# A change to a kernel

A Trainium2 kernel in raw Bass. Each change is traced through the code before it is run; then its result is given, and at the end why.

## The inputs

The reference program's inputs, by name, type and shape:

~~~text
x: float32 [1, 512, 512]
ctx_1024: float32 [1, 8192, 512]
L0_xattn_Wq: float32 [512, 512]
L0_xattn_bq: float32 [512]
L0_xattn_Wk: float32 [512, 512]
L0_xattn_bk: float32 [512]
L0_xattn_Wv: float32 [512, 512]
L0_xattn_bv: float32 [512]
L0_xattn_Wo: float32 [512, 512]
L0_xattn_bo: float32 [512]
L0_attn_W_qkv: float32 [512, 1536]
L0_attn_qn_w: float32 [512]
L0_attn_kn_w: float32 [512]
L0_attn_W_out: float32 [512, 512]
L0_attn_b_out: float32 [512]
L0_ffn_Wr: float32 [512, 8]
L0_ffn_router_bias: float32 [8]
L0_ffn_Wg: float32 [4, 512, 256]
L0_ffn_Wu: float32 [4, 512, 256]
L0_ffn_Wd: float32 [4, 256, 512]
L0_ffn_conv_w: float32 [4, 1, 512]
L0_ffn_conv_b: float32 [512]
~~~

## The kernel

This version passes the check below. Parts that the changes do not touch are left out, as marked.

~~~python
from contextlib import ExitStack
import concourse.bass as bass
from concourse import mybir
ALU = mybir.AluOpType
ACT = mybir.ActivationFunctionType
AX = mybir.AxisListType
F32 = mybir.dt.float32
F32R = mybir.dt.float32r
P = 128
D = 512
C = D // P
T = 512
TT = T // P
KEYS = 8192
PK = 2 * P
NP = KEYS // PK
TILES = KEYS // P
SB = 16
QB = 32
TB = T // QB
NSB = TILES // SB
AHEAD = SB + 6
RING = 22
PB = 4
CNB = 3
HALF = T // 2
SCALE = float(D // 16) ** -0.5
LN_EPS = 1e-5
RMS_EPS = 1e-6
DEN_EPS = 1e-6
TOP_EPS = 1e-9
DH = 32
HG = P // DH
HW = DH + 1
VW = HG * HW
# ... lines 36 to 39 left out
LEAD = 3
RAMP = 4
SUB_LEAD = 8
PAIRED = ((NSB - 1) * SB - 2, NSB * SB - 2)
E = 8
EM = 4
HID = 256
IC = HID // P
M = EM * IC
TAPS = 4
WARM = 7
PAD = TAPS - 1
LOWEST = -3.0e38
ARENA = 184
PIECE = C * HID
PIECES = [("g", 0), ("u", 0), ("g", 1), ("u", 1), ("d", 0), ("g", 2), ("u", 2), ("d", 1), ("g", 3), ("u", 3),
          ("d", 2), ("d", 3)]
COLS = {}
NCOLS = 0
# ... lines 59 to 61 left out
ROWS = {"bo": (0, D), "kn": (D, 2 * D), "b_out": (2 * D, 3 * D), "rb": (3 * D, 3 * D + E)}
NROWS = 3 * D + E
def perceiver_block(nc, x, ctx_t, ctx_n, wq_t, wk_in, wv_in, wo_t, wqkv_in, wout_in, pieces, cols_in, rows_in, taps_in, out):
    with ExitStack() as stack:
        def sb(name, shape, dt=F32, on=stack):
            return on.enter_context(nc.sbuf_tensor(name, shape, dt))
        def sem(name):
            return stack.enter_context(nc.semaphore(name))
        bank = stack.enter_context(nc.psum_tensor("bank", [P, 8, 512], F32))
        ident = sb("ident", [P, P])
        cols = sb("cols", [P, NCOLS])
        rows = sb("rows", [P, NROWS])
# ... lines 74 to 86 left out
        def col(name, i):
            a = COLS[name] + i
            return cols[:, a:a + 1]
        def row(name):
            a, b = ROWS[name]
            return rows[:, a:b]
        def at(kib, name, shape, dt=F32):
            size = 4
            for n in shape[1:]:
                size *= n
            assert kib * 1024 + size <= ARENA * 1024
            return nc.alloc_sbuf_tensor_at(name, shape, dt, offset=base + int(kib * 1024))
        def parts(kib, name, shape):
            size = 4
            for n in shape[1:]:
                size *= n
            return at(kib, name + "_h", shape, F32R), at(kib + size / 1024, name + "_l", shape, F32R)
        xT = parts(0, "xT", [P, C, T])
# ... lines 105 to 133 left out
        def stat(n, width=1):
            return small[:, n * TT:(n + width) * TT]
# ... lines 136 to 145 left out
        w2 = {"k": parts(16, "w2_k", [P, C, D]), "out": parts(144, "w2_out", [P, C, D]),
              "q": parts(96, "w2_q", [P, C, D]), "v": parts(112, "w2_v", [P, C, D])}
# ... lines 148 to 154 left out
        ks = at(72, "ks", [P, TT, D])
        vs = at(80, "vs", [P, TT, C * HG, HW])
# ... lines 157 to 159 left out
        def late_stat(a, *dims):
            n = 1
            for d in dims:
                n *= d
            v = late[:, a:a + n]
            names = " ".join("abc"[:len(dims)])
            sizes = {"abc"[i]: dims[i] for i in range(len(dims))}
            return v.rearrange(f"p ({names}) -> p {names}", **sizes) if len(dims) > 1 else v
# ... lines 168 to 188 left out
        xn_rows = nc.dram_tensor("xn_rows", (PAD + T, D), F32, kind="Internal").ap()
# ... lines 190 to 293 left out
        v2_psum = sem("v2_psum")
# ... lines 295 to 301 left out
        kw_ready = sem("kw_ready")
        k_ready = sem("k_ready")
        v_ready = sem("v_ready")
        qrT_ready = sem("qrT_ready")
        kv_psum = sem("kv_psum")
# ... lines 307 to 334 left out
        def wait(eng, s, n):
            if isinstance(n, int) and n <= 0:
                return
            eng.wait_ge(s, n)
        def products_of(q):
            return (q + 1 + (q in PAIRED)) * C
        def exponents_at(k):
            if k == RAMP:
                return [q for q in (k + LEAD - 1, k + LEAD) if q < TILES]
            q = k + LEAD - (k < RAMP)
            return [q] if 0 <= q < TILES else []
        block = stack.enter_context(nc.Block())
        @block.sync
        def _(sp):
            def load_wv(e):
                sp.dma_start(wv_raw[:, e, :], wv_in[e]).then_inc(wv_loaded[e], 16)
            def load_wo(e):
                sp.dma_start(wo_raw[:, e, :], wo_t[e]).then_inc(wo_loaded[e], 16)
            def load_wv0(h):
                part = slice(h * HALF, (h + 1) * HALF)
                sp.dma_start(wv_raw[:, 0, part], wv_in[0][:, part]).then_inc(wv0_loaded[h], 16)
            def load_wo0(h):
                part = slice(h * HALF, (h + 1) * HALF)
                sp.dma_start(wo_raw[:, 0, part], wo_t[0][:, part]).then_inc(wo0_loaded[h], 16)
            def load_x(t):
                sp.dma_start(xs[:, t, :], x[t]).then_inc(x_loaded[t], 16)
# ... lines 361 to 373 left out
            for e in range(C):
                sp.dma_start(wq_raw[:, e, :], wq_t[e]).then_inc(wq_loaded[e], 16)
            sp.dma_start(cols[:], cols_in).then_inc(cols_loaded, 16)
            sp.dma_start(wk_raw[:], wk_in).then_inc(wk_loaded, 16)
            for b in range(2):
                sp.dma_start(raw_t[b][:], ctx_t[b]).then_inc(rawt_loaded[b], 16)
            sp.dma_start(rows[:], rows_in.partition_broadcast(P)).then_inc(rows_loaded, 16)
            for b in range(2):
                sp.dma_start(raw_n[b][:], ctx_n[b]).then_inc(rawn_loaded[b], 16)
# ... lines 383 to 403 left out
            def write_rows(t):
                sp.wait_ge(xn_ready, 2 * TT + t + 1)
                sp.dma_start(xn_rows[PAD + t * P:PAD + (t + 1) * P, :], xn[:, t, :]).then_inc(rows_written, 16)
            for n in range(2, len(PIECES)):
                sp.wait_ge(piece_ready, n - 1)
                sp.dma_start(piece_raw[n % 2][:], pieces[n]).then_inc(piece_loaded[n % 2], 16)
                if n == 8:
                    sp.wait_ge(kv_psum, C)
                    sp.dma_start(taps[:], taps_in.partition_broadcast(P)).then_inc(taps_loaded, 16)
                if n == 10:
# ... lines 414 to 434 left out
        def _(pool):
# ... lines 436 to 440 left out
            def split_wo(e):
                pool.wait_ge(wo_loaded[e], 16)
                pool.tensor_copy(wo[0][:, e, :], wo_raw[:, e, :]).then_inc(wo_high, 1)
                pool.wait_ge(wo_high, e - 1)
                pool.tensor_tensor(wo[1][:, e, :], wo_raw[:, e, :], wo[0][:, e, :].bitcast(F32), ALU.subtract).then_inc(wo_ready, 1)
# ... lines 446 to 458 left out
            a = COLS["wr"]
            wr_raw = cols[:, a:a + C * E].rearrange("p (c e) -> p c e", c=C)
            pool.tensor_copy(wr[:, :, 0, :], wr_raw).then_inc(wr_high, 1)
            pool.wait_ge(wr_high, 1)
# ... lines 463 to 465 left out
            for e in range(C):
                dst = bv_term if e else bv_wo
                if e == 0:
                    pool.wait_ge(wo0_loaded[0], 16)
                    pool.wait_ge(wo0_loaded[1], 16)
                else:
                    pool.wait_ge(bv_step, 2 * e - 1)
                pool.tensor_scalar(dst[:], wo_raw[:, e, :], col("bv", e), None, ALU.mult).then_inc(bv_step, 1)
# ... lines 474 to 483 left out
            made = 2
            for h in range(HG):
                pool.memset(kvmask[h * DH:(h + 1) * DH, h, :], 1.0).then_inc(masks_ready, 1)
                made += 1
                pool.wait_ge(masks_ready, made)
# ... lines 489 to 492 left out
            def low_w2(name, h):
                part = slice(2 * h, 2 * h + 2)
                pool.wait_ge(w2_high, 2 * W2_ORDER.index(name) + h + 1)
                pool.tensor_tensor(w2[name][1][:, part, :], w2_raw[name][:, part, :], w2[name][0][:, part, :].bitcast(F32),
                                   ALU.subtract).then_inc(w2_ready, 1)
            def split_k2(h):
                part = slice(2 * h, 2 * h + 2)
                pool.wait_ge(w2_loaded["k"], 16)
                pool.tensor_copy(w2["k"][0][:, part, :], w2_raw["k"][:, part, :]).then_inc(k2_high, 1)
                pool.wait_ge(k2_high, h + 1)
                pool.tensor_tensor(w2["k"][1][:, part, :], w2_raw["k"][:, part, :], w2["k"][0][:, part, :].bitcast(F32),
                                   ALU.subtract).then_inc(k2_ready, 1)
            for p in range(NP):
                pool.wait_ge(cnh_ready, p + 1)
                pool.tensor_tensor(cn[p % CNB][1][:], raw_n[p % 2][:], cn[p % CNB][0][:].bitcast(F32),
                                   ALU.subtract).then_inc(cnl_ready, 1)
                if p in K2_SPLIT:
                    split_k2(K2_SPLIT[p])
                if 3 <= p % (SB // 2) < 3 + C and p > SB // 2:
                    n, c = p // (SB // 2), p % (SB // 2) - 3
                    pool.wait_ge(alpha_ready, n)
                    pool.wait_ge(acc_added, (n - 1) * C + c + 1)
                    pool.tensor_tensor(acc[:, c, :], acc[:, c, :], alpha_b[:], ALU.mult).then_inc(acc_scaled, 1)
            pool.wait_ge(xl_ready, 2 * TT)
            for name in W2_LOW_ORDER:
                for h in range(2):
                    low_w2(name, h)
            pool.wait_ge(y_psum, TT)
            pool.memset(vs[:, :, :, DH:HW], 1.0).then_inc(pads_ready, 1)
            def split_piece(n):
                pool.wait_ge(piece_loaded[n % 2], 16 * (n // 2 + 1))
                pool.tensor_copy(piece[n][0][:], piece_raw[n % 2][:]).then_inc(piece_high, 1)
                pool.wait_ge(piece_high, n + 1)
                pool.tensor_tensor(piece[n][1][:], piece_raw[n % 2][:], piece[n][0][:].bitcast(F32),
                                   ALU.subtract).then_inc(piece_ready, 1)
            pool.wait_ge(y_psum, TT)
            for n in range(0, 4):
                split_piece(n)
            pool.wait_ge(xn_ready, 2 * TT)
            for t in range(TT):
                pool.tensor_tensor(xs[:, t, :], xs[:, t, :], row("b_out"), ALU.add).then_inc(bout_added, 1)
            pool.wait_ge(v2_psum, TT)
            for n in range(4, 8):
                split_piece(n)
            pool.wait_ge(la_psum, TT)
            pool.memset(tap_term[0:PAD, :], 0.0).then_inc(pads_ready, 1)
            for n in range(8, 10):
                split_piece(n)
            pool.wait_ge(z_psum, TT)
            for n in range(10, 12):
                split_piece(n)
            steps = [0]
            def conv_chain(ins):
                ins.then_inc(conv_step, 1)
                steps[0] += 1
                pool.wait_ge(conv_step, steps[0])
            pool.wait_ge(taps_loaded, 16)
            for t in range(TT):
                pool.wait_ge(xn_ready, 2 * TT + t + 1)
                if t == 1:
                    pool.wait_ge(cw_ready, 1)
                conv_chain(pool.tensor_tensor(conv[:, t, :], xn[:, t, :], taps[:, PAD, :], ALU.mult))
                conv_chain(pool.tensor_tensor(conv[:, t, :], conv[:, t, :], taps[:, TAPS, :], ALU.add))
                pool.wait_ge(shift_loaded[t % 2], 16 * PAD * (t // 2 + 1))
                for j in range(1, TAPS):
                    conv_chain(pool.tensor_tensor(tap_term[:], shifted[t % 2][:, j - 1, :], taps[:, PAD - j, :], ALU.mult))
                    ins = pool.tensor_tensor(conv[:, t, :], conv[:, t, :], tap_term[:], ALU.add)
                    if j < PAD:
                        conv_chain(ins)
                ins.then_inc(conv_ready, 1)
        def terms_with(e, t):
            return e * TT + t + 1 + 2 * min(TT, IC * (e + 1)) + (TT - 1 if e == EM - 2 else 0)
        XT_BANKS = (0, 1, 2, 3)
        Q_BANKS = (0, 1, 2, 3)
        S_BANKS = (4, 5)
        MISC = 7
        WVO_BANKS = (4, 5, 6, 7)
        Y_BANKS = (4, 5, 2, 3)
        X1_BANKS = (6, 7, 0, 1)
        K_BANKS = (4, 2, 2, 3)
        V_BANKS = (5, 3, 0, 1)
        QT_BANKS = (6, 7, 4, 5)
        KV_BANKS = (4, 5, 6, 7)
        LA_BANKS = (2, 0, 4, 6)
        HEAD_BANKS = (2, 3, 0, 1)
        X2_BANKS = (4, 5, 6, 7)
        MASKS = 2 + HG + E - 1
        def p_bank(q):
            return (6, 5)[q % 2] if q >= TILES - AHEAD + 4 else 6
        @block.scalar
        def _(act):
            def std_of(n):
                t = n % TT
                act.wait_ge(var_ready, n + 1)
                act.activation(std[:, t:t + 1], var[:, t:t + 1], ACT.Sqrt).then_inc(std_ready, 1)
            def high_xT(n, banks):
                t = n % TT
                act.wait_ge(xnT_psum, n + 1 if n < TT else n + 1 - TT)
                act.copy(xT[0][:, :, t * P:(t + 1) * P],
                         bank[:, banks[t], :].rearrange("p (c t) -> p c t", c=C)).then_inc(xh_ready, 1)
            def apply_of(n):
                t = n % TT
                act.wait_ge(shift_ready, n + 1)
                act.activation(xn[:, t, :], xs[:, t, :], ACT.Identity, bias=shift[:, t:t + 1],
                               scale=rstd[:, t:t + 1]).then_inc(xn_ready, 1)
            def high_wq(e):
                act.wait_ge(wq_loaded[e], 16)
                act.copy(wq[0][:, e, :], wq_raw[:, e, :]).then_inc(wq_high, 1)
            def high_wv(e):
                act.wait_ge(wv_loaded[e], 16)
                act.copy(wv[0][:, e, :], wv_raw[:, e, :]).then_inc(wv_high, 1)
            act.dma_start(wo_raw[:, 0, 0:HALF], wo_t[0][:, 0:HALF]).then_inc(wo0_loaded[0], 16)
            act.wait_ge(ones_ready, 1)
            act.activation(root_table[:], ones[:], ACT.Sqrt)
            def high_wv0(h):
                part = slice(h * HALF, (h + 1) * HALF)
                act.wait_ge(wv0_loaded[h], 16)
                act.copy(wv[0][:, 0, part], wv_raw[:, 0, part]).then_inc(wv0_high, 1)
            def high_wo0(h):
                part = slice(h * HALF, (h + 1) * HALF)
                act.wait_ge(wo0_loaded[h], 16)
                act.copy(wo[0][:, 0, part], wo_raw[:, 0, part]).then_inc(wo0_high, 1)
            high_wv0(0)
            high_wo0(1)
            high_wv0(1)
            high_wv(1)
            act.wait_ge(wo_loaded[1], 16)
            act.copy(wo[0][:, 1, :], wo_raw[:, 1, :]).then_inc(wo1_high, 1)
            std_of(0)
            high_wv(2)
# ... lines 623 to 637 left out
            act.wait_ge(wk_loaded, 16)
            act.copy(wk[0][:], wk_raw[:]).then_inc(wk_high, 1)
            def high_ct(p):
                act.wait_ge(rawt_loaded[p % 2], 16 * (p // 2 + 1))
                wait(act, s_done, 2 * p - 2)
                act.copy(ct[p % 2][0][:], raw_t[p % 2][:]).then_inc(cth_ready, 1)
            def high_cn(p):
                act.wait_ge(rawn_loaded[p % 2], 16 * (p // 2 + 1))
                if p >= CNB:
                    act.wait_ge(pv_done, products_of(2 * (p - CNB) + 1))
                if p == 0:
                    act.wait_ge(key_step, 2 + P // QB)
                act.copy(cn[p % CNB][0][:], raw_n[p % 2][:]).then_inc(cnh_ready, 1)
            act.wait_ge(cols_loaded, 16)
            for c in range(C):
# ... lines 653 to 657 left out
            for c in range(C):
                act.copy(wvo[0][:, c, :], bank[:, WVO_BANKS[c], :]).then_inc(wvoh_ready, 1)
            for c in range(C):
                act.wait_ge(qk_psum, c + 1)
                act.copy(qk[0][:, c, :], bank[:, Q_BANKS[c], :]).then_inc(qkh_ready, 1)
            def keep(i):
                act.wait_ge(s_done, i + 1)
                act.copy(ring[:, i % RING, :], bank[:, S_BANKS[i % 2], :]).then_inc(kept, 1)
            def exponents(q):
                act.wait_ge(sub_done, q + 1)
                if q >= PB:
                    act.wait_ge(pv_done, products_of(q - PB))
                act.activation(ph[q % PB][:], ring[:, q % RING, :], ACT.Exp, scale=SCALE).then_inc(ph_ready, 1)
                wait(act, den_done, q if p_bank(q) == p_bank(q - 1) else q - 1)
                if p_bank(q) == S_BANKS[1]:
                    act.wait_ge(max_done, TILES)
                act.activation(bank[:, p_bank(q), :], ring[:, q % RING, :], ACT.Exp, scale=SCALE).then_inc(exp_done, 1)
            def rescale(n):
                act.wait_ge(alpha_diff, n)
                act.activation(alpha_b[:], alpha_b[:], ACT.Exp, scale=SCALE).then_inc(alpha_ready, 1)
            def high_w2(name, h):
                part = slice(2 * h, 2 * h + 2)
                act.wait_ge(w2_loaded[name], 16)
                act.copy(w2[name][0][:, part, :], w2_raw[name][:, part, :]).then_inc(w2_high, 1)
            for s in range(TILES + AHEAD):
                k = s - AHEAD
# ... lines 684 to 687 left out
                if s % SB == 4 and s > 2 * SB and s // SB <= NSB:
                    rescale(s // SB - 1)
                if s < TILES:
                    keep(s)
                for q in exponents_at(k):
                    exponents(q)
                if k % 2 == 0 and 0 <= k // 2 + 2 < NP:
                    high_cn(k // 2 + 2)
                if k in W2_HIGH:
                    high_w2(*W2_HIGH[k])
            for c in range(C):
                act.wait_ge(acc_added, (NSB - 1) * C + c + 1)
                act.copy(onT[0][:, c, :], acc[:, c, :]).then_inc(xh_ready, 1)
            for h in range(2):
                high_w2("v", h)
            for h in range(2):
                high_w2("q", h)
            for t in range(TT):
                std_of(TT + t)
                if t == 1:
                    high_xT(2 * TT, X1_BANKS)
                apply_of(TT + t)
                if t == 1:
                    high_xT(2 * TT + 1, X1_BANKS)
            act.wait_ge(w2_ready, 2)
            def square_of(t):
                act.wait_ge(k2_psum, t + 1)
                wait(act, k_ssq, t)
                act.activation(square[:], bank[:, K_BANKS[t], :], ACT.Square,
                               accum_out=ssq[:, t:t + 1]).then_inc(k_ssq, 1)
                act.wait_ge(ms_ready, t + 1)
                act.activation(rms[:, t:t + 1], rms[:, t:t + 1], ACT.Sqrt).then_inc(rms_ready, 1)
            def keep_v(t):
                act.wait_ge(v2_psum, t + 1)
                act.copy(vs[:, t, :, 0:DH], bank[:, V_BANKS[t], :].rearrange("p (n k) -> p n k", k=DH)).then_inc(v_ready, 1)
            def queries(c):
                act.wait_ge(q2_psum, c + 1)
                act.activation(qrT[:, c, :], bank[:, QT_BANKS[c], :], ACT.Relu, scale=col("qn", c)).then_inc(qrT_ready, 1)
                act.activation(squares[:, c, :], bank[:, QT_BANKS[c], :], ACT.Square).then_inc(squares_ready, 1)
            square_of(0)
            keep_v(0)
            high_xT(2 * TT + 2, X1_BANKS)
            high_xT(2 * TT + 3, X1_BANKS)
            square_of(1)
            keep_v(1)
            for c in range(C):
                queries(c)
            square_of(2)
            act.wait_ge(sum_step, C + P // QB + 2)
            act.activation(rms_q, mean_sq, ACT.Sqrt).then_inc(rmsq_ready, 1)
            square_of(3)
            keep_v(2)
            keep_v(3)
            for t in range(TT - 1):
                high_xT(3 * TT + t, HEAD_BANKS)
            std_of(2 * TT)
            apply_of(2 * TT)
            high_xT(3 * TT + 3, HEAD_BANKS)
            std_of(2 * TT + 1)
            apply_of(2 * TT + 1)
            high_xT(4 * TT, X2_BANKS)
            std_of(2 * TT + 2)
            high_xT(4 * TT + 1, X2_BANKS)
            apply_of(2 * TT + 2)
            high_xT(4 * TT + 2, X2_BANKS)
            std_of(2 * TT + 3)
            apply_of(2 * TT + 3)
            high_xT(4 * TT + 3, X2_BANKS)
            def high_hid(m):
                act.wait_ge(hid_full_ready, m + 1)
                wait(act, down_psum, (m - 2) * TT)
                act.copy(hid[m % 3][0][:], hid_full[m % 2][:]).then_inc(hidh_ready, 1)
            for m in range(M):
                act.wait_ge(g_psum, m + 1)
# ... lines 762 to 765 left out
                if m == 1:
                    act.wait_ge(route_psum, 1)
                    act.copy(score_rows[:], bank[0:2 * E, 4, :]).then_inc(rows_ready, 1)
                    act.wait_ge(route_step, 1)
                    act.activation(sig[:], logits[:], ACT.Sigmoid).then_inc(sig_ready, 1)
# ... lines 771 to 777 left out
        def _(dve):
            lnc = [0]
            def ln_chain(ins):
                ins.then_inc(ln_step, 1)
                lnc[0] += 1
                dve.wait_ge(ln_step, lnc[0])
            def ln_stats(n):
                t = n % TT
                ln_chain(dve.bn_stats(stats[:, t, :], xs[:, t, :]))
                ln_chain(dve.bn_aggr(mv[:, t, :], stats[:, t, :]))
                dve.tensor_scalar(var[:, t:t + 1], mv[:, t, 1:2], LN_EPS, None, ALU.add).then_inc(var_ready, 1)
            def ln_scale(n):
                t = n % TT
                dve.wait_ge(std_ready, n + 1)
                ln_chain(dve.reciprocal(rstd[:, t:t + 1], std[:, t:t + 1]))
                dve.tensor_scalar(shift[:, t:t + 1], mv[:, t, 0:1], rstd[:, t:t + 1], -1.0, ALU.mult,
                                  ALU.mult).then_inc(shift_ready, 1)
            def low_xT(n, banks):
                t = n % TT
                dve.wait_ge(xh_ready, n + 1)
                dve.tensor_tensor(xT[1][:, :, t * P:(t + 1) * P],
                                  bank[:, banks[t], :].rearrange("p (c t) -> p c t", c=C),
                                  xT[0][:, :, t * P:(t + 1) * P].bitcast(F32), ALU.subtract).then_inc(xl_ready, 1)
            def first_stats(t):
                dve.wait_ge(x_loaded[t], 16)
                ln_stats(t)
            def low_wv(e):
                dve.wait_ge(wv_high, e)
                dve.tensor_tensor(wv[1][:, e, :], wv_raw[:, e, :], wv[0][:, e, :].bitcast(F32), ALU.subtract).then_inc(wv_ready, 1)
            def low_wv0(h):
                part = slice(h * HALF, (h + 1) * HALF)
                dve.wait_ge(wv0_high, h + 1)
                dve.tensor_tensor(wv[1][:, 0, part], wv_raw[:, 0, part], wv[0][:, 0, part].bitcast(F32),
                                  ALU.subtract).then_inc(wv0_ready, 1)
            def low_wo0(h):
                part = slice(h * HALF, (h + 1) * HALF)
                if h == 0:
                    dve.wait_ge(wo0_ready, 1)
                else:
                    dve.wait_ge(wo0_high, 1)
                dve.tensor_tensor(wo[1][:, 0, part], wo_raw[:, 0, part], wo[0][:, 0, part].bitcast(F32),
                                  ALU.subtract).then_inc(wo0_ready, 1)
            dve.wait_ge(wo0_loaded[0], 16)
            dve.tensor_copy(wo[0][:, 0, 0:HALF], wo_raw[:, 0, 0:HALF]).then_inc(wo0_ready, 1)
            low_wv0(0)
            low_wo0(0)
# ... lines 824 to 842 left out
            def low_ct(p):
                dve.wait_ge(cth_ready, p + 1)
                dve.tensor_tensor(ct[p % 2][1][:], raw_t[p % 2][:], ct[p % 2][0][:].bitcast(F32),
                                  ALU.subtract).then_inc(ctl_ready, 1)
# ... lines 847 to 865 left out
            def sum_key_terms():
                dve.wait_ge(qb_step, C)
                dve.tensor_tensor(qb[:, 0:2, :], qb[:, 0:2, :], qb[:, 2:4, :], ALU.add).then_inc(qb_step, 1)
                dve.wait_ge(qb_step, C + 1)
                dve.tensor_tensor(qb[:, 0, :], qb[:, 0, :], qb[:, 1, :], ALU.add).then_inc(qb_step, 1)
            def gather_parts(sem, count):
                for g in range(1, P // QB):
                    dve.tensor_copy(parts_max[0:QB, g, :], parts_max[g * QB:(g + 1) * QB, 0, :]).then_inc(sem, 1)
                dve.wait_ge(sem, count + P // QB - 1)
            def key_terms():
                dve.wait_ge(qb_step, C + 2)
                dve.transpose(flipped[:], qb[:, 0, :]).then_inc(key_step, 1)
                dve.wait_ge(key_step, 1)
                dve.reduce_sum(parts_max[:, 0, :], flipped[:].rearrange("p (b k) -> p b k", k=QB), AX.X).then_inc(key_step, 1)
                dve.wait_ge(key_step, 2)
                gather_parts(key_step, 2)
                dve.reduce_sum(key_bias[:], parts_max[0:QB].rearrange("p g b -> p b g"), AX.X).then_inc(key_step, 1)
            def sum_bias():
                dve.wait_ge(bv_step, 2 * C - 1)
                dve.wait_ge(key_step, 2 + P // QB)
                dve.transpose(flipped[:], bv_wo[:]).then_inc(bias_step, 1)
                dve.wait_ge(bias_step, 1)
                dve.reduce_sum(parts_max[:, 0, :], flipped[:].rearrange("p (b k) -> p b k", k=QB), AX.X).then_inc(bias_step, 1)
            def gather_bias():
                dve.wait_ge(bias_step, 2)
                gather_parts(bias_step, 2)
                dve.reduce_sum(block_max, parts_max[0:QB].rearrange("p g b -> p b g"), AX.X).then_inc(bias_step, 1)
                dve.wait_ge(bias_step, 6)
                for g in range(P // QB):
                    dve.tensor_copy(shift_q[g * QB:(g + 1) * QB, :], block_max).then_inc(bias_step, 1)
            def spread_bias():
                dve.wait_ge(bias_step, 10)
                dve.wait_ge(rows_loaded, 16)
                dve.transpose(y_bias[:].rearrange("p (b k) -> p b k", k=QB),
                              shift_q[:].unsqueeze(2).to_broadcast([P, TB, QB])).then_inc(bias_step, 1)
                dve.wait_ge(bias_step, 11)
                dve.tensor_tensor(y_bias[:], y_bias[:], row("bo"), ALU.add).then_inc(y_bias_ready, 1)
            def low_on(c):
                dve.wait_ge(xh_ready, TT + c + 1)
                dve.tensor_tensor(onT[1][:, c, :], acc[:, c, :], onT[0][:, c, :].bitcast(F32),
                                  ALU.subtract).then_inc(xl_ready, 1)
            def peak(i):
                n, first = i // SB, i % SB == 0
                dve.wait_ge(kept, i + 1)
                if first:
                    if n > 0:
                        dve.wait_ge(top_step, STEPS * (n - 1) + 1)
                    dve.tensor_copy(top[:], bank[:, S_BANKS[i % 2], :]).then_inc(max_done, 1)
                else:
                    dve.wait_ge(max_done, i)
                    dve.tensor_tensor(top[:], top[:], bank[:, S_BANKS[i % 2], :],
                                      ALU.max).then_inc(max_done, 1)
            STEPS = 8
            def flip_top(n):
                dve.wait_ge(max_done, (n + 1) * SB)
                dve.transpose(flipped[:], top[:]).then_inc(top_step, 1)
                dve.wait_ge(top_step, STEPS * n + 1)
                dve.reduce_max(parts_max[:, 0, :], flipped[:].rearrange("p (b k) -> p b k", k=QB), AX.X).then_inc(top_step, 1)
# ... lines 924 to 938 left out
            def spread_shift(n):
                dve.wait_ge(shift_ready_q, P // QB * (n + 1))
                dve.transpose(shift_b[n % 2][:].rearrange("p (b k) -> p b k", k=QB),
                              shift_q[:].unsqueeze(2).to_broadcast([P, TB, QB])).then_inc(shiftb_ready, 1)
            def shrink(n):
                dve.wait_ge(shiftb_ready, n + 1)
                wait(dve, acc_scaled, (n - 1) * C)
                dve.tensor_tensor(alpha_b[:], shift_b[(n - 1) % 2][:], shift_b[n % 2][:],
                                  ALU.subtract).then_inc(alpha_diff, 1)
            def lower_by_shift(q):
                dve.wait_ge(shiftb_ready, q // SB + 1)
                dve.wait_ge(kept, q + 1)
                dve.tensor_tensor(ring[:, q % RING, :], ring[:, q % RING, :], shift_b[q // SB % 2][:],
                                  ALU.subtract).then_inc(sub_done, 1)
            def low_p(q):
                dve.wait_ge(exp_done, q + 1)
                dve.wait_ge(ph_ready, q + 1)
                if q >= PB:
                    dve.wait_ge(pv_done, products_of(q - PB))
                dve.tensor_tensor(pl[q % PB][:], bank[:, p_bank(q), :], ph[q % PB][:].bitcast(F32),
                                  ALU.subtract).then_inc(pl_ready, 1)
            def add_den(q):
                n = q // SB
                if q == 0:
                    dve.tensor_copy(psum_keys[:], bank[:, p_bank(q), :]).then_inc(den_done, 1)
                    return
                dve.wait_ge(den_done, q)
                if q % SB == 0:
                    dve.wait_ge(alpha_ready, n)
                    dve.tensor_tensor(psum_keys[:], psum_keys[:], alpha_b[:], ALU.mult).then_inc(den_step, 1)
                    dve.wait_ge(den_step, n)
                dve.tensor_tensor(psum_keys[:], psum_keys[:], bank[:, p_bank(q), :], ALU.add).then_inc(den_done, 1)
            def add_acc(n, c):
                last = (n + 1) * SB - 1
                if last - 1 in PAIRED:
                    dve.wait_ge(pv_done, (last - 1) * C + 2 * (c + 1))
                else:
                    dve.wait_ge(pv_done, last * C + c + 1)
                if n == 0:
                    dve.tensor_copy(acc[:, c, :], bank[:, c, :]).then_inc(acc_added, 1)
                else:
                    dve.wait_ge(acc_scaled, (n - 1) * C + c + 1)
                    dve.tensor_tensor(acc[:, c, :], acc[:, c, :], bank[:, c, :], ALU.add).then_inc(acc_added, 1)
            def lowered_by(k):
                n = (k + LEAD) // SB
                if k < RAMP:
                    return k + LEAD
                if n != NSB - 2:
                    return min(k + LEAD + 1, TILES)
                twice = n * SB + 2 * (k + LEAD - n * SB) + 2
                return min((n + 1) * SB, max(k + LEAD + 1, min(k + SUB_LEAD, twice)))
# ... lines 990 to 1053 left out
            def scale_k(t):
                dve.wait_ge(k_ssq, t + 1)
                dve.tensor_scalar(rms[:, t:t + 1], ssq[:, t:t + 1], 1.0 / D, RMS_EPS, ALU.mult, ALU.add).then_inc(ms_ready, 1)
                dve.wait_ge(rms_ready, t + 1)
                dve.reciprocal(rrms[:, t:t + 1], rms[:, t:t + 1]).then_inc(rrms_ready, 1)
                dve.wait_ge(rrms_ready, t + 1)
                dve.scalar_tensor_tensor(out=ks[:, t, :], in0=bank[:, K_BANKS[t], :], scalar=rrms[:, t:t + 1],
                                         in1=row("kn"), op0=ALU.mult, op1=ALU.mult).then_inc(kw_ready, 1)
            def relu_k(t):
                dve.wait_ge(kw_ready, t + 1)
                dve.tensor_scalar(ks[:, t, :], ks[:, t, :], 0.0, None, ALU.max).then_inc(k_ready, 1)
            def add_squares(c):
                dve.wait_ge(squares_ready, c + 1)
                wait(dve, sum_step, c - 1)
                dve.tensor_tensor(squares[:, 0, :], squares[:, 0, :], squares[:, c, :], ALU.add).then_inc(sum_step, 1)
# ... lines 1069 to 1097 left out
            for c in range(C):
                dve.wait_ge(kv_psum, c + 1)
                dve.tensor_tensor(kv[:, c, :].rearrange("p (h w) -> p h w", h=HG),
                                  bank[:, KV_BANKS[c], 0:HW].unsqueeze(1).to_broadcast([P, HG, HW]), kvmask[:],
# ... lines 1102 to 1135 left out
            def route(ins):
                ins.then_inc(route_step, 1)
                rc[0] += 1
                dve.wait_ge(route_step, rc[0])
# ... lines 1140 to 1162 left out
            def experts(m):
                dve.wait_ge(silu_ready, m + 1)
                dve.wait_ge(u_psum, m + 1)
                wait(dve, hid_ready, m - 1)
                dve.tensor_tensor(hid_full[m % 2][:], act_g[m % 2][:], bank[:, 2 + m % 2, :], ALU.mult).then_inc(hid_full_ready, 1)
            def low_hid(m):
                dve.wait_ge(hidh_ready, m + 1)
                dve.tensor_tensor(hid[m % 3][1][:], hid_full[m % 2][:], hid[m % 3][0][:].bitcast(F32),
                                  ALU.subtract).then_inc(hid_ready, 1)
            terms = [0]
            last_term = [0] * TT
            def add_term(t, in0, scalar):
                wait(dve, xs_added, last_term[t])
                if scalar is None:
                    ins = dve.tensor_tensor(xs[:, t, :], xs[:, t, :], in0, ALU.add)
                else:
                    ins = dve.scalar_tensor_tensor(out=xs[:, t, :], in0=in0, scalar=scalar, in1=xs[:, t, :],
                                                   op0=ALU.mult, op1=ALU.add)
                ins.then_inc(xs_added, 1)
                terms[0] += 1
                last_term[t] = terms[0]
            def add_expert(e):
                for t in range(TT):
                    dve.wait_ge(down_psum, (e * IC + IC - 1) * TT + t + 1)
                    add_term(t, bank[:, 4 + t, :], cw[:, t, e:e + 1])
            def add_conv(t):
                dve.wait_ge(conv_ready, t + 1)
                add_term(t, conv[:, t, :], None)
# ... lines 1191 to 1215 left out
        def _(pe):
            def transpose_tile(src, t, dst):
                for c in range(C):
                    ins = pe.transpose(bank[:, dst, c * P:(c + 1) * P], src[:, t, c * P:(c + 1) * P], ident[:])
                return ins
            def project(dst, lhs, rhs, starts=True, stops=True, cols=slice(0, 512), rows=slice(0, P)):
                n = len(lhs)
                for c in range(n):
                    (a_h, a_l), (b_h, b_l) = lhs[c], rhs[c]
                    for k, (a, b) in enumerate(((a_h, b_h), (a_h, b_l), (a_l, b_h))):
                        ins = pe.matmul(bank[rows, dst, cols], a, b, start=(starts and c == 0 and k == 0),
                                        stop=(stops and c == n - 1 and k == 2))
                return ins
            def cut(w, c, a, b):
                return w[0][:, c, a:b], w[1][:, c, a:b]
            def warm(products):
                some = ones[:].to_broadcast([P, P])
                for n in range(products):
                    pe.matmul(bank[:, 3, 0:P], some, some, start=True, stop=True)
            pe.wait_ge(ones_ready, 1)
            warm(WARM)
            def transpose_x(t):
                pe.wait_ge(xn_ready, t + 1)
                transpose_tile(xn, t, XT_BANKS[t]).then_inc(xnT_psum, 1)
            def first_part(c, h, k):
                a = wv[(0, 1, 0)[k]][:, 0, c * P:(c + 1) * P]
                b = wo[(0, 0, 1)[k]][:, 0, h * HALF:(h + 1) * HALF]
                pe.matmul(bank[:, WVO_BANKS[c], h * HALF:(h + 1) * HALF], a, b, start=(h == 0 and k == 0),
                          stop=False)
# ... lines 1245 to 1261 left out
            def fold_pass(e, k):
                for c in range(C):
                    a = wv[(0, 0, 1)[k]][:, e, c * P:(c + 1) * P]
                    ins = pe.matmul(bank[:, WVO_BANKS[c], :], a, wo[(0, 1, 0)[k]][:, e, :], start=False,
                                    stop=(e == C - 1 and k == 2))
                    if e == C - 1 and k == 2:
                        ins.then_inc(wvo_psum, 1)
                    if (e, k, c) == (C - 1, 2, 1):
                        transpose_x(3)
            transposed_at = {(2, 1): 0, (2, 2): 1, (3, 1): 2}
            for e in range(1, C):
# ... lines 1273 to 1289 left out
                if (e, 2) in transposed_at:
                    transpose_x(transposed_at[e, 2])
            def queries_first(e, part=slice(0, T)):
                pe.wait_ge(xl_ready, part.stop // P)
                pe.wait_ge(wq_ready, e + 1)
                ins = project(Q_BANKS[e], [cut(wq, e, c * P, (c + 1) * P) for c in range(C)],
                              [cut(xT, c, part.start, part.stop) for c in range(C)], cols=part)
                if part.stop == T:
                    ins.then_inc(q_psum, 1)
# ... lines 1299 to 1312 left out
            def scores(i):
# ... lines 1314 to 1320 left out
                for c in range(C):
                    if i == 0 and c > 0:
                        pe.wait_ge(qkl_ready, c + 1)
                    keys = slice(j * P, (j + 1) * P)
                    pe.matmul(bank[:, dst, :], ct[i // 2 % 2][0][:, c, keys], qk[0][:, c, :], start=(c == 0), stop=False)
                    pe.matmul(bank[:, dst, :], ct[i // 2 % 2][0][:, c, keys], qk[1][:, c, :], start=False, stop=False)
# ... lines 1327 to 1329 left out
            def weighted(q, c):
                first, final = q % SB == 0, q % SB == SB - 1
                keys = cn[q // 2 % CNB]
                d = slice(c * P, (c + 1) * P)
                pe.matmul(bank[:, c, :], keys[0][:, q % 2, d], ph[q % PB][:], start=first, stop=False)
                pe.matmul(bank[:, c, :], keys[0][:, q % 2, d], pl[q % PB][:], start=False, stop=False)
                return pe.matmul(bank[:, c, :], keys[1][:, q % 2, d], ph[q % PB][:], start=False, stop=final)
            def values(q):
                pe.wait_ge(cnl_ready, q // 2 + 1)
                pe.wait_ge(pl_ready, q + 1)
                for c in range(C):
                    if q % SB == 0 and q > 0:
                        pe.wait_ge(acc_added, (q // SB - 1) * C + c + 1)
                    ins = weighted(q, c)
                    ins.then_inc(pv_done, 1)
            def paired(q, c):
                weighted(q, c).then_inc(pv_done, 1)
                weighted(q + 1, c).then_inc(pv_done, 1)
# ... lines 1348 to 1363 left out
            def transpose_x1(t):
                pe.wait_ge(xn_ready, TT + t + 1)
                transpose_tile(xn, t, X1_BANKS[t]).then_inc(xnT_psum, 1)
            def sum_out(t, c):
                return project(Y_BANKS[t], [cut(onT, c, t * P, (t + 1) * P)], [cut(wvo, c, 0, D)], starts=(c == 0),
                               stops=(c == C - 1))
            for t in range(TT):
                if t == 0:
                    pe.wait_ge(xl_ready, TT + 1)
                if Y_BANKS[t] < C:
                    pe.wait_ge(acc_added, (NSB - 1) * C + Y_BANKS[t] + 1)
                sum_out(t, 0)
            for t in range(TT):
                for c in range(1, C):
                    if t == 0:
                        pe.wait_ge(xl_ready, TT + c + 1)
                    ins = sum_out(t, c)
                ins.then_inc(y_psum, 1)
                if t == TT - 2:
                    transpose_x1(0)
            transpose_x1(1)
            pe.wait_ge(k2_ready, 2)
            def keys_of(t):
                pe.wait_ge(xl_ready, 2 * TT + t + 1)
                if t < 2:
                    pe.wait_ge(x1_ready, 2 * t + 1)
                if t == 2:
                    pe.wait_ge(kw_ready, 2)
                if t == 3:
                    pe.wait_ge(v_ready, 2)
                project(K_BANKS[t], [cut(xT, c, t * P, (t + 1) * P) for c in range(C)],
                        [cut(w2["k"], c, 0, D) for c in range(C)]).then_inc(k2_psum, 1)
            def values_of(t):
                pe.wait_ge(w2_ready, 2)
                if t < 2:
                    pe.wait_ge(x1_ready, 2 * t + 2)
                else:
                    pe.wait_ge(xl_ready, 2 * TT + t + 1)
                project(V_BANKS[t], [cut(xT, c, t * P, (t + 1) * P) for c in range(C)],
                        [cut(w2["v"], c, 0, D) for c in range(C)]).then_inc(v2_psum, 1)
            def queries_of(e):
                pe.wait_ge(w2_ready, 2 * 2)
                pe.wait_ge(xl_ready, 3 * TT)
                if e == 2:
                    pe.wait_ge(kw_ready, 1)
                if e == 3:
                    pe.wait_ge(v_ready, 1)
                project(QT_BANKS[e], [cut(w2["q"], c, e * P, (e + 1) * P) for c in range(C)],
                        [cut(xT, c, 0, T) for c in range(C)]).then_inc(q2_psum, 1)
            keys_of(0)
            values_of(0)
            transpose_x1(2)
            transpose_x1(3)
            keys_of(1)
            values_of(1)
            for e in range(C):
                queries_of(e)
            keys_of(2)
            keys_of(3)
            values_of(2)
            values_of(3)
            pe.wait_ge(pads_ready, 1)
            pe.wait_ge(squares_ready, C)
            for t in range(TT):
                pe.wait_ge(k_ready, t + 1)
                pe.wait_ge(v_ready, t + 1)
                for c in range(C):
                    for h in range(HG):
                        n = c * HG + h
                        ins = pe.matmul(bank[h * DH:(h + 1) * DH, KV_BANKS[c], 0:HW], ks[:, t, n * DH:(n + 1) * DH],
                                        vs[:, t, n, :], start=(t == 0), stop=(t == TT - 1),
                                        tile_position=(0, h * DH))
                    if t == TT - 1:
                        ins.then_inc(kv_psum, 1)
            def linear(t, chunks=range(C)):
                pe.wait_ge(qrT_ready, C)
                for c in chunks:
                    if t == 0:
                        pe.wait_ge(kv_ready, c + 1)
                    ins = pe.matmul(bank[:, LA_BANKS[t] + c // 2, c % 2 * VW:(c % 2 + 1) * VW],
                                    qrT[:, c, t * P:(t + 1) * P], kv[:, c, :], start=True, stop=True)
                if c == C - 1:
                    ins.then_inc(la_psum, 1)
            linear(0)
            linear(1)
            linear(2, (0, 1))
            def transpose_heads(t):
                if t > 0:
                    pe.wait_ge(heads_ready, t + 2)
                    transpose_tile(heads, t, HEAD_BANKS[t]).then_inc(xnT_psum, 1)
                    return
                for c in range(C):
                    if c % 2 == 0:
                        pe.wait_ge(heads_ready, c // 2 + 1)
                    ins = pe.transpose(bank[:, HEAD_BANKS[0], c * P:(c + 1) * P], heads[:, 0, c * P:(c + 1) * P], ident[:])
                ins.then_inc(xnT_psum, 1)
            def transpose_x2(t):
                pe.wait_ge(xn_ready, 2 * TT + t + 1)
                transpose_tile(xn, t, X2_BANKS[t]).then_inc(xnT_psum, 1)
            transpose_heads(0)
            linear(2, (2, 3))
            linear(TT - 1)
            transpose_heads(1)
            pe.wait_ge(w2_ready, 2 * len(W2_ORDER))
            for t in range(TT):
                pe.wait_ge(xl_ready, 3 * TT + t + 1)
                if t == TT - 1:
                    transpose_x2(0)
                for half in ((0, 1), (2, 3)):
                    if t == TT - 1 and half[0] > 0:
                        transpose_x2(1)
                    ins = project(HEAD_BANKS[t], [cut(xT, c, t * P, (t + 1) * P) for c in half],
                                  [cut(wout, c, 0, D) for c in half], starts=(half[0] == 0), stops=(half[0] > 0))
                ins.then_inc(z_psum, 1)
                if t < 2:
                    transpose_heads(t + 2)
            def route():
                pe.wait_ge(xl_ready, 5 * TT)
                pe.wait_ge(wr_ready, 1)
                for c in range(C):
                    both = wr[:, c].rearrange("p s e -> p (s e)")
                    pe.matmul(bank[0:2 * E, 4, :], both, xT[0][:, c, :], start=(c == 0), stop=False)
                    ins = pe.matmul(bank[0:2 * E, 4, :], both, xT[1][:, c, :], start=False, stop=(c == C - 1))
                ins.then_inc(route_psum, 1)
            def expert(kind, e, chunks):
                return [w[:].rearrange("p (c n) -> p c n", c=chunks) for w in piece[order[kind, e]]]
            def gates(m, part=slice(0, T)):
                e, i = m // IC, m % IC
                pe.wait_ge(xl_ready, 4 * TT + part.stop // P)
                pe.wait_ge(piece_ready, order["g", e] + 1)
                wait(pe, silu_ready, m - 1)
                ins = project(m % 2, [cut(expert("g", e, C), c, i * P, (i + 1) * P) for c in range(C)],
                              [cut(xT, c, part.start, part.stop) for c in range(C)], cols=part)
                if part.stop == T:
                    ins.then_inc(g_psum, 1)
            def values(m, part=slice(0, T)):
                e, i = m // IC, m % IC
                pe.wait_ge(piece_ready, order["u", e] + 1)
                wait(pe, hid_full_ready, m - 1)
                ins = project(2 + m % 2, [cut(expert("u", e, C), c, i * P, (i + 1) * P) for c in range(C)],
                              [cut(xT, c, part.start, part.stop) for c in range(C)], cols=part)
                if part.stop == T:
                    ins.then_inc(u_psum, 1)
            def down(m):
                e, i = m // IC, m % IC
                pe.wait_ge(piece_ready, order["d", e] + 1)
                pe.wait_ge(hid_ready, m + 1)
                if m == 0:
                    pe.wait_ge(route_step, 2)
                for t in range(TT):
                    if e > 0 and i == 0:
                        pe.wait_ge(xs_added, terms_with(e - 1, t))
                    project(4 + t, [tuple(h[:, t * P:(t + 1) * P] for h in hid[m % 3])],
                                  [cut(expert("d", e, IC), i, 0, D)], starts=(i == 0),
                            stops=(i == IC - 1)).then_inc(down_psum, 1)
            first, second = slice(0, HALF), slice(HALF, T)
# ... lines 1520 to 1542 left out
def kernel(x, ctx_1024, L0_xattn_Wq, L0_xattn_bq, L0_xattn_Wk, L0_xattn_bk, L0_xattn_Wv, L0_xattn_bv, L0_xattn_Wo,
# ... lines 1544 to 1548 left out
    def on_partitions(w):
        w = np.asarray(w)
        return np.ascontiguousarray(w.reshape(-1, P, w.shape[-1]).transpose(1, 0, 2))
    def column(v):
        return np.asarray(v).reshape(-1, P).T
# ... lines 1554 to 1575 left out
    args = {name: nc.dram_tensor(name, a.shape, mybir.dt.from_np(a.dtype), kind="ExternalInput").ap()
            for name, a in arrays.items()}
    out = nc.dram_tensor("out", (TT, P, D), F32, kind="ExternalOutput").ap()
# ... lines 1579 to 1582 left out
~~~

## The check

Each version is built for the chip and then run in the instruction-level simulator with its race detector on. The run must end, and the outputs must be finite and agree with the reference within bounds. A version can fail by a data race, a semaphore race, a deadlock, NaN or inf, wrong values, a read of memory that it has not written, or a refusal by the build. The simulator fills memory that was never written with NaN and refuses most reads of bytes that still belong to an earlier tile.

## Change 1, to the kernel above

~~~diff
--- before.py
+++ after.py
@@ -531,7 +531,7 @@
             pool.wait_ge(xn_ready, 2 * TT)
             for t in range(TT):
                 pool.tensor_tensor(xs[:, t, :], xs[:, t, :], row("b_out"), ALU.add).then_inc(bout_added, 1)
-            pool.wait_ge(v2_psum, TT)
+            pool.wait_ge(v2_psum, TT + 1)
             for n in range(4, 8):
                 split_piece(n)
             pool.wait_ge(la_psum, TT)
@@ -570,7 +570,8 @@
         Y_BANKS = (4, 5, 2, 3)
         X1_BANKS = (6, 7, 0, 1)
         K_BANKS = (4, 2, 2, 3)
-        V_BANKS = (5, 3, 0, 1)
+        V_BANKS = (5, 3, 0)
+        LAST_V = (1, 2)
         QT_BANKS = (6, 7, 4, 5)
         KV_BANKS = (4, 5, 6, 7)
         LA_BANKS = (2, 0, 4, 6)
@@ -718,8 +719,14 @@
                 act.wait_ge(ms_ready, t + 1)
                 act.activation(rms[:, t:t + 1], rms[:, t:t + 1], ACT.Sqrt).then_inc(rms_ready, 1)
             def keep_v(t):
-                act.wait_ge(v2_psum, t + 1)
-                act.copy(vs[:, t, :, 0:DH], bank[:, V_BANKS[t], :].rearrange("p (n k) -> p n k", k=DH)).then_inc(v_ready, 1)
+                if t < TT - 1:
+                    act.wait_ge(v2_psum, t + 1)
+                    act.copy(vs[:, t, :, 0:DH], bank[:, V_BANKS[t], :].rearrange("p (n k) -> p n k", k=DH)).then_inc(v_ready, 1)
+                    return
+                for h in range(2):
+                    act.wait_ge(v2_psum, TT + h)
+                    act.copy(vs[:, t, h * 2 * HG:(h + 1) * 2 * HG, 0:DH],
+                             bank[:, LAST_V[h], h * HALF:(h + 1) * HALF].rearrange("p (n k) -> p n k", k=DH)).then_inc(v_ready, 1)
             def queries(c):
                 act.wait_ge(q2_psum, c + 1)
                 act.activation(qrT[:, c, :], bank[:, QT_BANKS[c], :], ACT.Relu, scale=col("qn", c)).then_inc(qrT_ready, 1)
@@ -1399,8 +1406,16 @@
                     pe.wait_ge(x1_ready, 2 * t + 2)
                 else:
                     pe.wait_ge(xl_ready, 2 * TT + t + 1)
-                project(V_BANKS[t], [cut(xT, c, t * P, (t + 1) * P) for c in range(C)],
-                        [cut(w2["v"], c, 0, D) for c in range(C)]).then_inc(v2_psum, 1)
+                rows = [cut(xT, c, t * P, (t + 1) * P) for c in range(C)]
+                if t < TT - 1:
+                    project(V_BANKS[t], rows, [cut(w2["v"], c, 0, D) for c in range(C)]).then_inc(v2_psum, 1)
+                    return
+                for h in range(2):
+                    part = slice(h * HALF, (h + 1) * HALF)
+                    if h == 1:
+                        pe.wait_ge(kw_ready, 3)
+                    project(LAST_V[h], rows, [cut(w2["v"], c, part.start, part.stop) for c in range(C)],
+                            cols=part).then_inc(v2_psum, 1)
             def queries_of(e):
                 pe.wait_ge(w2_ready, 2 * 2)
                 pe.wait_ge(xl_ready, 3 * TT)
@@ -1424,17 +1439,18 @@
             values_of(3)
             pe.wait_ge(pads_ready, 1)
             pe.wait_ge(squares_ready, C)
-            for t in range(TT):
-                pe.wait_ge(k_ready, t + 1)
-                pe.wait_ge(v_ready, t + 1)
-                for c in range(C):
-                    for h in range(HG):
-                        n = c * HG + h
-                        ins = pe.matmul(bank[h * DH:(h + 1) * DH, KV_BANKS[c], 0:HW], ks[:, t, n * DH:(n + 1) * DH],
-                                        vs[:, t, n, :], start=(t == 0), stop=(t == TT - 1),
-                                        tile_position=(0, h * DH))
-                    if t == TT - 1:
-                        ins.then_inc(kv_psum, 1)
+            for pair in range(2):
+                for t in range(TT):
+                    pe.wait_ge(k_ready, t + 1)
+                    pe.wait_ge(v_ready, t + 1 if t < TT - 1 else TT + pair)
+                    for c in (2 * pair, 2 * pair + 1):
+                        for h in range(HG):
+                            n = c * HG + h
+                            ins = pe.matmul(bank[h * DH:(h + 1) * DH, KV_BANKS[c], 0:HW], ks[:, t, n * DH:(n + 1) * DH],
+                                            vs[:, t, n, :], start=(t == 0), stop=(t == TT - 1),
+                                            tile_position=(0, h * DH))
+                        if t == TT - 1:
+                            ins.then_inc(kv_psum, 1)
             def linear(t, chunks=range(C)):
                 pe.wait_ge(qrT_ready, C)
                 for c in chunks:
~~~

### Trace

1. Hunks, in order.
 - Pool: the wait before `split_piece(4..7)` goes from `v2_psum` 4 to 5.
 - Bank tables: `V_BANKS` becomes (5, 3, 0) and `LAST_V = (1, 2)` is new.
 - ScalarE `keep_v`: tiles 0 to 2 are as before. Tile 3 becomes two copies from banks 1 and 2 into head ranges of `vs`, each incrementing `v_ready`.
 - PE `values_of`: tile 3 becomes two column-half projections into banks 1 and 2, the second after `kw_ready` 3, each incrementing `v2_psum`.
 - PE key/value product loop: two passes over t, chunks (0, 1) and then (2, 3). The last tile waits for `v_ready` 4 or 5.

2. Counts of `v2_psum`. Calls 0, 1 and 2 give 1, 2 and 3. Call 3 gives 4 at h=0 and 5 at h=1. ScalarE waits for `t + 1` = 1, 2, 3 and then `TT + h` = 4, 5. Pool waits for 5, the new total, so all value projections have ended before pieces 4 to 7 are split. With 4, the second half could still be reading its weights or `xT`. Only PE increments this semaphore in the printed lines, and the Trainium skill's tensor engine page states that matmuls complete in program order. The counts are exact.

3. Counts of `v_ready`. `keep_v(0..2)` give 3, then the halves give 4 and 5. Printed waiters are `queries_of(3)` at 1, `keys_of(3)` at 2, and the product loop. In that loop t = 0, 1, 2 wait for 1, 2, 3 in both passes. At t=3 pass 0 waits for 4 and pass 1 for 5. No wait exceeds 5, and ScalarE alone makes the increments.

4. Shapes. `HG` is 4, so h=0 writes `vs[:, 3, 0:8, 0:32]` and h=1 writes heads 8:16. The source is 256 columns, rearranged as 8 x 32, so the sizes agree. Head n is column range 32n, thus columns 256:512 are heads 8 to 15. The projection writes `bank[:, LAST_V[h], part]` with weights cut at the same `part`: a 256-column output inside one bank. Each half has its own `start` at c=0, k=0 and its own `stop`. The operands are fp32 PSUM reads by ScalarE and SBUF writes, which are legal. The local name `rows` in `values_of` is assigned before use and leaves the outer tile alone. `project` has its own parameter of that name.

5. Is bank 1 free at h=0? Its previous tenant is the x1 transpose of tile 3 (`X1_BANKS[3]` = 1). The copy to `xT[0]` precedes `low_xT`, whose completion raises `xl_ready`. `values_of(3)` waits for `2 * TT + 4`. Both reads are over, as for the full tile earlier.

6. Is bank 2 free at h=1? `K_BANKS` puts tiles 1 and 2 there. `keys_of(2)` waits for `kw_ready` 2, then writes it. Its readers are the ScalarE Square in `square_of(2)` and the VectorE `scalar_tensor_tensor` in `scale_k(2)`. The latter follows `dve.wait_ge(k_ssq, t + 1)` = 3 and raises `kw_ready` to 3 on completion. The new `pe.wait_ge(kw_ready, 3)` therefore covers both, provided scale calls run in tile order. The call lines are left out, but `square_of(0..3)` on ScalarE blocks on each `ms_ready` in turn and `relu_k(t)` counts the same way. Keys tile 3 uses bank 3 and is not disturbed.

7. Can the new wait hang? `kw_ready` 3 needs `k_ssq` 3 and `rms_ready` 3. ScalarE reaches `square_of(2)` after `queries(0..3)`, needing `q2_psum` 4 and `k2_psum` 3. Both come from PE work issued before `values_of(3)`. `square_of(2)` precedes `keep_v(2)` and `keep_v(3)`. VectorE must issue the `ms_ready` increment and the sqrt wait there without anything from the later ScalarE work. `keys_of(3)`'s own needs, `v_ready` 2 and `kw_ready` already at 2, are met earlier too. No circle appears in the printed lines.

8. The rest of the chain: PE finishes h=0 and then h=1. ScalarE does the `sum_step` wait, `square_of(3)` on `k2_psum` 4, `keep_v(2)`, and `keep_v(3)` on 4 and 5. PE after h=1 waits for `pads_ready`, `squares_ready` 4, `k_ready` and `v_ready`. None of the ScalarE steps needs the product loop. This closes.

9. Product loop, pass 0: c = 0, 1, n = 0..7, banks 4 and 5. At t=3 it reads `vs[:, 3, 0:8, :]`, the data part written by the h=0 copy (`v_ready` 4), with the pad column from the Pool memset (`pads_ready` 1). Pass 1: c = 2, 3, n = 8..15, banks 6 and 7, reading heads 8:16 after `v_ready` 5. The halves match the chunks.

10. Do the accumulation bits survive the reorder? Each (c, h) owns one bank and one 32-partition quadrant. `start` at t=0 clears only that bank x quadrant, by the Trainium skill's PSUM page. Pass 1 starts in banks 6 and 7, so partial sums in 4 and 5 are not touched. Between t=0 and t=3 of one (c, h) no other start hits its region. The sums are the same in the same order over t.

11. Bank collision between PE and VectorE? `kv_psum` reaches 1 and 2 at the end of pass 0 for c = 0, 1, and 3 and 4 at the end of pass 1. VectorE reads `KV_BANKS[c]` after `c + 1`, banks 4 and 5, while PE writes 6 and 7. The old tenants of 4 to 7 (queries) are covered by `squares_ready` 4, waited for before both passes. The c order of the increments is 0, 1, 2, 3, as before.

12. Is `kv` written while pass 1 still reads `ks` and `vs`? Now `kv[:, 0]` and `kv[:, 1]` may be written during all of pass 1, not only the tail of t=3. `ks` covers 72 to 80 KiB, `vs` 80 to 88.25 KiB. The placement of `kv` is in a left-out line, so an overlap cannot be judged. No printed line shows one. The taps load waits for `kv_psum` C = 4, the end of pass 1, so it remains after every read of `ks` and `vs`.

13. Later users of the banks. `linear(0)` writes banks 2 and 3. The ScalarE read of bank 2 (second half) raised `v_ready` 5, which PE awaited in pass 1. Bank 3's key readers ended before `k_ready` 4. `linear(1)` writes banks 0 and 1, read by `keep_v(2)` and the first half, at `v_ready` 4. `linear(2)` and `linear(3)` use 4 to 7 after `linear(0)` waited for `kv_ready` 4. `HEAD_BANKS[0]` = 2 follows `heads_ready`. All close.

14. Weighing. No fault is found. The riskiest new access is the PE write of the second half into bank 2, just used by keys tile 2. It is closed by `pe.wait_ge(kw_ready, 3)` before it and by `v_ready` 5 before `linear(0)`. The remaining doubt is the unseen place of `kv` and any unseen waiter. The forecast is a pass.

Verdict before the run: it passes the check (chance of passing: 90 in 100).

### Result

The version passed the check. It also gave the right result on a Trainium2 chip.

## Why change 1 passed

A near version failed with a data race:

~~~text
PsumBankConflict: PSUM bank conflict (core 0): Activation READ(bank) and the earlier PE WRITE(bank) both use PSUM bank 1, partitions 0-31, and nothing orders them: the earlier instruction is PE instruction #1941 and engine Activation is only synchronized with PE instructions through #1929.
Prior Instruction I-5419 :  PE Matmult out=[dt.float32@bank_set+768:[[4096, 128], [1, 256]]] in=[dt.float32r@w2_v_h_117_set+1792:[[2048, 128], [1, 256]], dt.float32r@xT_l_50_set+1920:[[2048, 128], [1, 128]]] start_tensor_calc=False stop_tensor_calc=True tile_size=(128, 128) tile_position=(0, 0)  update:S[v2_psum]++1
[cut]
~~~

From that version to this one:

~~~diff
--- before.py
+++ after.py
@@ -571,5 +571,6 @@
         X1_BANKS = (6, 7, 0, 1)
         K_BANKS = (4, 2, 2, 3)
-        V_BANKS = (5, 3, 0, 1)
+        V_BANKS = (5, 3, 0)
+        LAST_V = (1, 2)
         QT_BANKS = (6, 7, 4, 5)
         KV_BANKS = (4, 5, 6, 7)
@@ -726,5 +727,5 @@
                     act.wait_ge(v2_psum, TT + h)
                     act.copy(vs[:, t, h * 2 * HG:(h + 1) * 2 * HG, 0:DH],
-                             bank[:, V_BANKS[t], h * HALF:(h + 1) * HALF].rearrange("p (n k) -> p n k", k=DH)).then_inc(v_ready, 1)
+                             bank[:, LAST_V[h], h * HALF:(h + 1) * HALF].rearrange("p (n k) -> p n k", k=DH)).then_inc(v_ready, 1)
             def queries(c):
                 act.wait_ge(q2_psum, c + 1)
@@ -1406,7 +1407,14 @@
                 else:
                     pe.wait_ge(xl_ready, 2 * TT + t + 1)
-                for part in (slice(0, HALF), slice(HALF, D)) if t == TT - 1 else (slice(0, D),):
-                    project(V_BANKS[t], [cut(xT, c, t * P, (t + 1) * P) for c in range(C)],
-                            [cut(w2["v"], c, part.start, part.stop) for c in range(C)], cols=part).then_inc(v2_psum, 1)
+                rows = [cut(xT, c, t * P, (t + 1) * P) for c in range(C)]
+                if t < TT - 1:
+                    project(V_BANKS[t], rows, [cut(w2["v"], c, 0, D) for c in range(C)]).then_inc(v2_psum, 1)
+                    return
+                for h in range(2):
+                    part = slice(h * HALF, (h + 1) * HALF)
+                    if h == 1:
+                        pe.wait_ge(kw_ready, 3)
+                    project(LAST_V[h], rows, [cut(w2["v"], c, part.start, part.stop) for c in range(C)],
+                            cols=part).then_inc(v2_psum, 1)
             def queries_of(e):
                 pe.wait_ge(w2_ready, 2 * 2)
~~~

The easiest break is in value tile 3, now split so that ScalarE drains the first half while PE computes the second. `act.wait_ge(v2_psum, TT + h)` releases the first copy at 4, when the second projection may still be writing. Column halves do not separate the engines. The Trainium skill's PSUM page states that two engines on one bank and quadrant collide even at disjoint columns, and the checker's message applies the same rule.

The near version kept both halves in `V_BANKS[t]`, bank 1. Its message names the write at `bank_set+768`, which is bank 1, column 256, with `update:S[v2_psum]++1`: the last matmul of the second half. ScalarE was synchronized only through #1929, 12 before #1941. One half is 4 chunks of 3 matmuls, so #1929 fits the end of the first half. The reader is likely the h=0 copy; the message gives no id for it.

`LAST_V = (1, 2)`, used by both `project(LAST_V[h], ...)` and the copy, places the concurrent write in bank 2. That bank held key tile 2, so `pe.wait_ge(kw_ready, 3)` is needed too. `scale_k(2)` reads the bank after `k_ssq` 3, hence after ScalarE's Square, and its read raises `kw_ready`. The second copy waits for `v2_psum` 5.

The trace in hindsight. Step 6 carried the forecast: the new write to bank 2 follows both readers of key tile 2 through `kw_ready` 3. The trace only partly reached the central risk. Step 5 asked whether bank 1 was free of its old tenant, and step 11 checked PE against VectorE. No step set ScalarE's h=0 read against PE's h=1 write and closed the pair by banks 1 and 2; step 14 named only the reuse of bank 2. Step 6 leaned on left-out `scale_k` calls, step 7 on left-out VectorE order, and step 12 left the place of `kv` open. The simulator pass shows no race or deadlock reported there. The chip run gave the right result, which does not by itself prove the ordering.

To carry over. When a PSUM tile is split so that one engine drains the first part while PE writes the second, check that the parts lie in different banks or at least different quadrants (disjoint columns are not enough), and that the borrowed bank's last readers are waited for.
